# A change to a kernel

A Trainium2 kernel in raw Bass. Each change is traced through the code before it is run; then its result is given, and at the end why.

## The inputs

From the reference program:

~~~python
kernel_name = 'mk_prb_d2_jaxref_r8_79d5a0'
~~~

The reference program's inputs, by name, type and shape:

~~~text
L0_attn_hidden_states: float32 [1, 1024, 512]
L0_attn_Wq: float32 [512, 512]
L0_attn_Wkv: float32 [512, 32]
L0_attn_Wo: float32 [512, 512]
L0_ffn_qweight: int32 [8, 512, 16]
L0_ffn_lut4: float32 [512, 16]
L0_ffn_lut8: float32 [512, 256]
L0_ffn_bias: float32 [512]
L1_attn_wq: float32 [4096, 512]
L1_attn_wk: float32 [1024, 512]
L1_attn_wv: float32 [1024, 512]
L1_attn_wo: float32 [512, 4096]
L1_ffn_gate_w: float32 [1376, 512]
L1_ffn_up_w: float32 [1376, 512]
L1_ffn_down_w: float32 [512, 1376]
L1_ffn_gate_a: float32 [16, 512]
L1_ffn_gate_b: float32 [1376, 16]
L1_ffn_up_a: float32 [16, 512]
L1_ffn_up_b: float32 [1376, 16]
L1_ffn_down_a: float32 [16, 1376]
L1_ffn_down_b: float32 [512, 16]
~~~

## The kernel

This version passes the check below. Parts that the changes do not touch are left out, as marked.

~~~python
from contextlib import ExitStack
import concourse.bass as bass
from concourse import mybir
ALU = mybir.AluOpType
ACT = mybir.ActivationFunctionType
AX = mybir.AxisListType
F32 = mybir.dt.float32
F32R = mybir.dt.float32r
BF16 = mybir.dt.bfloat16
F16 = mybir.dt.float16
I32 = mybir.dt.int32
P = 128
S, D = 1024, 512
ST, DT, BLK = S // P, D // P, 512
NB = S // BLK
# ... lines 16 to 21 left out
QT = H0 * HD0 // P
NQ = QT * NB
QRING = 4
KPARTS = (0, 0, 1, 1, 2, 2, 0)
# ... lines 26 to 29 left out
H1, KV1, HD1 = 32, 8, 128
G1 = H1 // KV1
FH, RANK = 1376, 16
FT = -(-FH // P)
FLAST = FH - (FT - 1) * P
RS, RROWS = 32, 96
BEGIN = 2 * P
class Count:
    def __init__(self, sem):
        self.sem, self.n = sem, 0
    def inc(self, ins, by=1):
# ... lines 41 to 43 left out
def products(pe, out, left, right, first, last):
    (lh, ll), (rh, rl) = left, right
    pe.matmul(out, lh, rh, start=first, stop=False)
    pe.matmul(out, lh, rl, start=False, stop=False)
    return pe.matmul(out, ll, rh, start=False, stop=last)
# ... lines 49 to 54 left out
            "resid": sb("resid", [P, ST, D], F32),
            "xth": sb("xth", [P, DT, S], F32R),
            "xtl": sb("xtl", [P, DT, S], F32R),
# ... lines 58 to 72 left out
        def sem(n):
            return ctx.enter_context(nc.semaphore(name + n))
        self.x, self.xn, self.bank = keep["resid"], xn, bank
        self.xth, self.xtl, self.identf = keep["xth"], keep["xtl"], keep["identf"]
# ... lines 77 to 79 left out
        self.step = sem("norm_step")
        self.sd_ready = sem("sd_ready")
        self.xn_ready, self.turned = sem("xn_ready"), sem("turned")
        self.high_ready, self.low_ready = sem("high_ready"), sem("low_ready")
    def low(self, nc, dve, st):
        dve.wait_ge(self.turned, st + 1)
        dve.wait_ge(self.high_ready, st + 1)
        nc.vector.tensor_tensor(self.xtl[:, :, st * P:(st + 1) * P], self.bank(st).rearrange("p (c s) -> p c s", c=DT),
                                self.xth[:, :, st * P:(st + 1) * P].bitcast(F32), ALU.subtract).then_inc(self.low_ready, 1)
    def vector(self, nc, dve, arrived, meanwhile=lambda: None, lows=ST):
        step = Count(self.step)
# ... lines 91 to 135 left out
def interleave(main, side):
    out, at = [], 0
    for i, step in enumerate(main):
        out.append(step)
        want = (i + 1) * len(side) // len(main)
        out += side[at:want]
        at = want
    return out
def layer0(nc, a, keep):
    ctx = ExitStack()
    with ctx:
        def sb(name, shape, dt=F32):
            return ctx.enter_context(nc.sbuf_tensor(name, shape, dt))
        def sem(name):
            return ctx.enter_context(nc.semaphore(name))
        resid, xth, xtl = keep["resid"], keep["xth"], keep["xtl"]
        identf, identb, masku = keep["identf"], keep["identb"], keep["masku"]
        ps = ctx.enter_context(nc.psum_tensor("ps0", [P, 8, 512], F32))
        def bank(b):
            return ps[:, b % 8, :]
# ... lines 156 to 170 left out
        negm = sb("negm", [P, 2, H0])
# ... lines 172 to 190 left out
            def sbl(name, shape, dt=F32):
                return late.enter_context(nc.sbuf_tensor(name, shape, dt))
# ... lines 193 to 234 left out
        ACCB, TURNB = 6, 7
# ... lines 236 to 604 left out
        def _(dve):
# ... lines 606 to 750 left out
            def normalise(t, hg):
                u = hg + (HG0 * t - 1)
                dve.wait_ge(acc_turned, u + 1)
                src = ps[:, TURNB, 0:P].rearrange("p (h d) -> p h d", h=4)
# ... lines 755 to 770 left out
            def group(t, hg):
# ... lines 772 to 820 left out
            with dve.If(some > 0):
                step = Count(rare_step)
                dve.wait_ge(luth_in, 16)
                dve.wait_ge(x1_ready, ST)
                def chained(ins):
                    dve.wait_ge(rare_step, step.inc(ins))
# ... lines 827 to 837 left out
                base, per = step.n, 2 * DT + 1
# ... lines 839 to 900 left out
W_RING, RAW_RING = 3, 2
TILES = ST + 1
# ... lines 903 to 961 stand in the diff
        def sb(name, shape, dt=F32):
            return ctx.enter_context(nc.sbuf_tensor(name, shape, dt))
        def sem(name):
            return ctx.enter_context(nc.semaphore(name))
        resid, xth, xtl = keep["resid"], keep["xth"], keep["xtl"]
        identf, identb, masku = keep["identf"], keep["identb"], keep["masku"]
        ps = ctx.enter_context(nc.psum_tensor("ps1", [P, 8, 512], F32))
        def bank(b):
            return ps[:, b % 8, :]
        qth, qtl = sb("qth", [P, G1, S], F32R), sb("qtl", [P, G1, S], F32R)
        kth, ktl = sb("kth", [P, S], F32R), sb("ktl", [P, S], F32R)
        k0h, k0l = sb("k0h", [P, 2 * P], F32R), sb("k0l", [P, 2 * P], F32R)
# ... lines 974 to 979 left out
        cos, sin = (keep["raw"][:, 2 * i:2 * i + 2, :].rearrange("p b c -> p (b c)") for i in range(2))
        kscale, tscale = sb("kscale", [P, P]), sb("tscale", [P, P])
        negm, rowsum, rinv = sb("negm1", [P, NHEADS]), sb("rowsum", [P, NHEADS]), sb("rinv", [P, NHEADS])
        norm = Norm(nc, ctx, keep, "l1_", None, bank)
        with ExitStack() as early:
            norm.xn = early.enter_context(nc.sbuf_tensor("xn1", [P, ST, D], F32))
        with ExitStack() as late:
# ... lines 987 to 993 stand in the diff
        vth, vtl = (keep["rot"][:, 2 * NB * BLK:3 * NB * BLK].bitcast(F16)[:, i * S:(i + 1) * S] for i in range(2))
        const_in = sem("c1_in")
        raw_in = [sem(f"raw_in{i}") for i in range(RAW_RING)]
        w_split, w_high = sem("w_split"), sem("w_high")
# ... lines 998 to 1005 stand in the diff
        next_in = [sem(f"next_in{i}") for i in range(3)]
        cleared, waited = sem("cleared"), sem("waited")
        block = ctx.enter_context(nc.Block())
        first, more, final = first_steps(), group_steps(True), group_steps(False)
        CHUNKS = NCHUNK + G1
        def length(j):
            return PAIRS[j][0] + 1
        def head(n):
# ... lines 1014 to 1025 stand in the diff
            return ps[:, 2 * (n % 2):2 * (n % 2) + 2, :].rearrange("p b c -> p (b c)")
        def shift(t):
            return P if (t + 1) % (BLK // P) == 1 and t else 0
# ... lines 1029 to 1036 stand in the diff
                    step(s, g)
                    if late_step and i >= lag:
                        late_step(steps[i - lag], g)
                if late_step:
                    for s in steps[max(0, len(steps) - lag):]:
                        late_step(s, g)
            go(first, -1)
            with eng.Fori(0, KV1 - 1) as g:
# ... lines 1045 to 1054 stand in the diff
                r = k % RAW_RING
                src = a["w1"][g, c] if c < NCHUNK else a["wo1"][g, c - NCHUNK]
                sp.dma_start(raw[:, r, :], src).then_inc(raw_in[r], 16)
# ... lines 1058 to 1070 left out
            def turn_v(g):
                sp.wait_ge(vt_low, 2 * g + 2)
                sp.sem_inc(waited, 1)
                sp.wait_ge(av_unit, g * NUNIT + 1)
                sp.sem_inc(waited, 1)
# ... lines 1076 to 1105 stand in the diff
                    load_chunk(sp, a, keep["raw"], j, j, which, P, next_in[j])
            araw = keep["araw"]
# ... lines 1108 to 1113 left out
            for r in range(3):
                for which, name in enumerate(("gate", "up")):
                    sp.dma_start(keep["rot"][RS * r:RS * r + RANK, which * BEGIN:(which + 1) * BEGIN], a[name + "_b"][:, 0:BEGIN]).then_inc(next_in[2], 16)
            sp.wait_ge(next_in[0], 48)
            sp.wait_ge(next_in[1], 48)
            sp.wait_ge(next_in[2], 16 * 10)
# ... lines 1120 to 1125 stand in the diff
                    norm.tensor(nc, pe, range(EARLY, ST))
                    pe.wait_ge(norm.low_ready, ST)
                if f < 4:
                    if isinstance(g, int) and g == 0:
                        if f == 0:
# ... lines 1131 to 1147 stand in the diff
                j, i = divmod(n, 2)
                t, p = PAIRS[j]
                h = 2 * p + i
# ... lines 1151 to 1158 stand in the diff
                out = qk_banks(n)[:, shift(t):2 * BLK]
                cut = BLK - shift(t)
                for c0, c1 in ((0, min(cut, width)), (cut, width)):
# ... lines 1162 to 1166 left out
            def av(u, g):
                j, k = UNITS[u]
                t = PAIRS[j][0]
                if k == 0:
                    pe.wait_ge(o_low, g * NPAIR + max(1, j))
# ... lines 1172 to 1188 stand in the diff
            def step(s, g):
                kind, i = s
                if kind == "proj":
                    proj(i, g + 1)
                elif kind == "qk":
# ... lines 1194 to 1198 left out
                elif kind == "out":
                    out(i, g)
            pe.wait_ge(cleared, 2)
            walk(pe, step)
        @block.scalar
# ... lines 1204 to 1212 stand in the diff
                        act.wait_ge(v_turned, gg * 32)
                    for b in range(NB):
                        nc.scalar.activation(vth[:, b * BLK:(b + 1) * BLK], bank(2 + b), ACT.Copy, scale=vscale[:].bitcast(F32)).then_inc(vt_high, 1)
                elif kind == "av":
                    j, k = UNITS[i]
                    t, p = PAIRS[j]
                    if k + 2 > t:
# ... lines 1220 to 1223 left out
                        nc.scalar.activation(oth[:, ab, 2 * p:2 * p + 2, :], ps[:, 6 + j % 2, 0:2 * P].rearrange("p (h q) -> p h q", h=2),
                                             ACT.Copy, scale=vback[:, 1:2].bitcast(F32)).then_inc(o_high, 1)
            def late_step(s, g):
                kind, n = s
                if kind in ("qk", "qknext"):
# ... lines 1229 to 1239 stand in the diff
            dve.sem_inc(y_added, 1)
            dve.sem_inc(o_low, 1)
            dve.sem_inc(av_unit, 1)
            nc.vector.memset(k0h[:].bitcast(F32), 0.0).then_inc(cleared, 1)
            nc.vector.memset(k0l[:].bitcast(F32), 0.0).then_inc(cleared, 1)
# ... lines 1245 to 1248 left out
            def rope(f, g):
                gg = g + 1
                r = f if f < 2 else f - 2
                c = HD1 ** -0.5 if f >= 4 else 1.0
                dve.wait_ge(proj_filled, gg * NFILL + (f + 1))
# ... lines 1254 to 1267 stand in the diff
            def power_of_two(gg):
                def chained(ins, n):
                    ins.then_inc(v_step, 1)
                    dve.wait_ge(v_step, gg * V_STEPS + n)
# ... lines 1272 to 1277 left out
            def low_v(b, gg):
                dve.wait_ge(vt_high, gg * 2 + (b + 1))
                cols = slice(b * BLK, (b + 1) * BLK)
                nc.vector.scalar_tensor_tensor(out=vtl[:, cols], in0=bank(2 + b), scalar=vscale[:].bitcast(F32), in1=vth[:, cols],
                                               op0=ALU.mult, op1=ALU.subtract).then_inc(vt_low, 1)
# ... lines 1283 to 1289 stand in the diff
                elif kind == "proj":
# ... lines 1291 to 1294 left out
                elif kind in ("qk", "qknext"):
                    gg = g + 1 if kind == "qknext" else g
                    if kind == "qknext" and i == 0:
                        nc.vector.tensor_copy(vback[:, 1:2], vback[:, 0:1]).then_inc(v_step, 1)
                    t = PAIRS[i // 2][0]
                    dve.wait_ge(qk_filled, gg * NHEADS + (i + 1))
                    if t:
# ... lines 1302 to 1315 stand in the diff
                    t, p = PAIRS[j]
                    if k + 2 > t:
                        dve.wait_ge(o_high, g * NPAIR + (j + 1))
                        ab = j % 2
                        nc.vector.scalar_tensor_tensor(out=otl[:, ab, 2 * p:2 * p + 2, :], in0=ps[:, 6 + j % 2, 0:2 * P].rearrange("p (h q) -> p h q", h=2),
                                                       scalar=vback[:, 1:2].bitcast(F32), in1=oth[:, ab, 2 * p:2 * p + 2, :].bitcast(F32),
                                                       op0=ALU.mult, op1=ALU.subtract).then_inc(o_low, 1)
                elif kind == "out":
# ... lines 1324 to 1332 stand in the diff
                    nc.vector.reciprocal(rinv[:, n - 1:n + 1], rowsum[:, n - 1:n + 1]).then_inc(rinv_ready, 1)
                    dve.wait_ge(rinv_ready, gg * NHEADS + n)
                    nc.vector.tensor_scalar(rinv[:, n - 1:n + 1], rinv[:, n - 1:n + 1], float(1 << P_SHIFT), None, ALU.mult).then_inc(rinv_ready, 1)
            walk(dve, step, 2, late_step)
        @block.gpsimd
        def _(pool):
            def split(src, high, low, n):
                pool.sem_inc(waited, 1)
# ... lines 1341 to 1367 stand in the diff
                if kind == "w":
                    pool.wait_ge(raw_in[i % RAW_RING], gg * (8 * CHUNKS) + 16 * (i // RAW_RING + 1))
                    if i >= W_RING:
                        pool.wait_ge(proj_filled, gg * NFILL + NB * (i - W_RING + 1))
                    else:
                        pool.wait_ge(proj_filled, gg * NFILL)
                    split(raw[:, i % RAW_RING, :], wh[:, i % W_RING, :], wl[:, i % W_RING, :], gg * CHUNKS + (i + 1))
                elif kind == "wo":
                    k = NCHUNK + i
                    pool.wait_ge(raw_in[k % RAW_RING], g * (8 * CHUNKS) + 16 * (k // RAW_RING + 1))
# ... lines 1378 to 1394 stand in the diff
                nc.gpsimd.memset(keep["rot"][0:RROWS, 0:2 * BEGIN], 0.0).then_inc(cleared, 1)
            pool.wait_ge(cleared, 3)
            walk(pool, step, 2, late_step, clear_low_rank)
def load_chunk(sp, a, raw, j, par, which, n, arrived):
    k = 3 * par + which
    if which < 2:
        name = "gate" if which == 0 else "up"
        src = a[name + "_last"] if n < P else a[name + "_main"][j]
        sp.dma_start(raw[:, k, 0:DT * n], src).then_inc(arrived, 16)
    else:
        src = a["down_main"][j] if n == P else a["down_last"]
# ... lines 1406 to 1408 left out
HSLOTS = 4
FOLD_IN_GATE_UP, FOLD_IN_DOWN = {2: 3, 3: 4, 5: 6, 7: 8, 9: 10}, {0: 2, 1: 5, 2: 7, 3: 9}
def gated(nc, a, keep):
    ctx = ExitStack()
    with ctx:
        def sb(name, shape, dt=F32):
            return ctx.enter_context(nc.sbuf_tensor(name, shape, dt))
        def sem(name):
            return ctx.enter_context(nc.semaphore(name))
        resid, xth, xtl = keep["resid"], keep["xth"], keep["xtl"]
        ps = ctx.enter_context(nc.psum_tensor("ps2", [P, 8, 512], F32))
        raw, low0 = keep["raw"], keep["rot"]
# ... lines 1421 to 1425 left out
        REST, FP = FH - BEGIN, FT * P
        LW = 2 * REST + D
        arep = sb("arep", [P, 2 * DT + FT, RROWS])
        sta = sb("sta", [RROWS, 2 * D + FP], F32R)
        stb = sb("stb", [RROWS, 2 * BEGIN], F32R)
        lraw, stc = sb("lraw", [RROWS, LW]), sb("stc", [RROWS, LW], F32R)
        raw_in = [sem(f"raw2_in{i}") for i in range(6)]
# ... lines 1433 to 1439 stand in the diff
        down_filled, added, out_done = sem("down_filled"), sem("added"), sem("out2_done")
        block = ctx.enter_context(nc.Block())
        GU_COLS, DB_COLS = slice(0, 2 * REST), slice(2 * REST, LW)
        A_TILES = ((4, 0, 4), (5, 4, 8), (4, 8, 12), (5, 12, 16), (4, 16, 19))
# ... lines 1444 to 1473 left out
        def _(sp):
# ... lines 1475 to 1478 left out
            for r in range(3):
                band = slice(RS * r, RS * r + RANK)
# ... lines 1481 to 1491 left out
        def _(pe):
            def turn_a(i):
                bank, c0, c1 = A_TILES[i]
# ... lines 1495 to 1501 left out
            def fold(j, which):
# ... lines 1503 to 1505 left out
                out, n = fold_bank(j, which), rows(j)
# ... lines 1507 to 1522 stand in the diff
                n, par = rows(j), j % 2
                for b in range(NB):
# ... lines 1525 to 1549 left out
            def down(i, members):
# ... lines 1551 to 1554 left out
                for t in range(ST):
# ... lines 1556 to 1559 left out
                    for j in members:
                        n, slot = rows(j), j % HSLOTS
# ... lines 1562 to 1589 left out
        def _(act):
            nc.scalar.activation(*spread(0, 2 * DT), ACT.Copy).then_inc(gu_spread, 1)
            def high_a(i):
                bank, c0, c1 = A_TILES[i]
# ... lines 1594 to 1597 left out
            def high(j, which):
                f = 3 * j + which
                act.wait_ge(fold_added, f + 1)
                part_free(act, j, which)
                nc.scalar.activation(part_tile(HIGH, j, which), raw_tile(j, which), ACT.Copy).then_inc(w_high, 1)
# ... lines 1603 to 1609 left out
            def hidden(j):
                n = rows(j)
                for b in range(NB):
                    act.wait_ge(hid_made, 2 * j + (b + 1))
                    slot_free(act, j)
                    nc.scalar.activation(hidh[0:n, j % HSLOTS, b * BLK:(b + 1) * BLK], hid[0:n, b, :], ACT.Copy).then_inc(hid_high, 1)
            high(0, 0)
            high(0, 1)
# ... lines 1618 to 1624 stand in the diff
            hidden(0)
            high_a(4)
            high(1, 2)
# ... lines 1628 to 1631 left out
            for i in range(len(DOWN)):
# ... lines 1633 to 1636 left out
                if i in FOLD_IN_DOWN:
                    high(FOLD_IN_DOWN[i], 2)
                if i == 0:
                    high_tile(3)
# ... lines 1641 to 1649 stand in the diff
                part = sta[RS:2 * RS, c0 * P:c1 * P]
                nc.vector.tensor_tensor(part, ps[RS:2 * RS, bank, 0:(c1 - c0) * P], part.bitcast(F32), ALU.subtract).then_inc(a_low, 1)
            nc.vector.memset(lraw[:, DB_COLS], 0.0).then_inc(l_zero, 1)
            split_a(0)
            split_a(1)
            def add(j, which):
# ... lines 1656 to 1660 left out
            def hidden(j):
                n = rows(j)
                for b in range(NB):
# ... lines 1664 to 1668 left out
                    nc.vector.tensor_tensor(hid[0:n, b, :], ps[0:n, 2 * b + 1, :], sg[0:n, b, :], ALU.mult).then_inc(hid_made, 1)
            add(0, 0)
# ... lines 1671 to 1679 stand in the diff
                add(j, which)
# ... lines 1681 to 1688 stand in the diff
                        add(j, which)
# ... lines 1690 to 1703 left out
        def _(pool):
            def low(j, which):
                f = 3 * j + which
                pool.wait_ge(w_high, f + 1)
                part_free(pool, j, which)
                nc.gpsimd.tensor_tensor(part_tile(LOW, j, which), raw_tile(j, which), part_tile(HIGH, j, which).bitcast(F32), ALU.subtract).then_inc(w_split, 1)
            def hidden(j):
                n, slot = rows(j), j % HSLOTS
                for b in range(NB):
# ... lines 1713 to 1715 left out
                    cols = slice(b * BLK, (b + 1) * BLK)
# ... lines 1717 to 1736 left out
def _constants():
# ... lines 1738 to 1767 left out
    cos, sin = np.cos(angle).astype(np.float32), np.sin(angle).astype(np.float32)
# ... lines 1769 to 1771 left out
    kscale = np.tile(key_scale[None, :], (P, 1))
    tscale = np.where(pos[:, None] >= 35 + 72, key_scale[None, :], 1.0).astype(np.float32)
# ... lines 1774 to 1809 left out
~~~

## The check

Each version is built for the chip and then run in the instruction-level simulator with its race detector on. The run must end, and the outputs must be finite and agree with the reference within bounds. A version can fail by a data race, a semaphore race, a deadlock, NaN or inf, wrong values, a read of memory that it has not written, or a refusal by the build. The simulator fills memory that was never written with NaN and refuses most reads of bytes that still belong to an earlier tile.

## Change 1, to the kernel above

~~~diff
--- before.py
+++ after.py
@@ -903,59 +903,56 @@
 AHEAD, SPLIT_AHEAD = 4, 2
 NPAIR, NUNIT, NHEADS = len(PAIRS), len(UNITS), 2 * len(PAIRS)
 NCHUNK, NFILL = 2 + G1, NB * (2 + G1)
-ROT_STEPS = 4 + 9
 NTOK = len(PAIRS) // 2
 CARRIED = 2 * AHEAD
 P_SHIFT, V_SHIFT = 15, 12
 V_STEPS = 8
+TAIL = NPAIR - AHEAD
 def group_steps(more):
     main = [[] for _ in PAIRS]
     for u, (j, k) in enumerate(UNITS):
         main[j].append(("av", u))
-    out = [("wo", i) for i in range(G1)]
-    for j in range(NPAIR):
-        side = []
-        if j + AHEAD < NPAIR:
-            side += [("qk", 2 * (j + AHEAD)), ("qk", 2 * (j + AHEAD) + 1)]
+    steps = []
+    for j in range(TAIL):
+        side = [("split", j + SPLIT_AHEAD), ("qk", 2 * (j + AHEAD)), ("qk", 2 * (j + AHEAD) + 1)]
         q, r = divmod(j, 4)
         if r == 0 and q:
-            side.insert(0, ("out", 2 * q - 2))
-            side.insert(2, ("out", 2 * q - 1))
-        if j + SPLIT_AHEAD < NPAIR:
-            side.insert(0, ("split", j + SPLIT_AHEAD))
-        if more and 4 <= j < 4 + W_RING:
-            side.append(("w", j - 4))
-        if more and j >= NPAIR - 2:
-            half = NFILL // 2
-            for f in range((j - NPAIR + 2) * half, (j - NPAIR + 3) * half):
-                side.append(("proj", f))
-                if f % NB == NB - 1 and f // NB + W_RING < NCHUNK:
-                    side.append(("w", f // NB + W_RING))
-        out += interleave(main[j], side)
-    outs = [("out", NTOK - 2), ("out", NTOK - 1)]
-    return out + (change(outs) if more else outs)
-def change(outs=()):
-    nxt = [("qknext", n) for n in range(CARRIED)]
-    splits = [("splitnext", j) for j in range(SPLIT_AHEAD)]
-    outs = [[o] for o in outs] or [[], []]
-    return [("vturn", 0), *nxt[0:2], *outs[0], *nxt[2:4], *outs[1], nxt[4], splits[0], *nxt[5:8], splits[1]]
+            side.insert(1, ("out", 2 * q - 2))
+            side.insert(3, ("out", 2 * q - 1))
+        if j < G1:
+            side.append(("wo", j))
+        if more and G1 <= j < G1 + W_RING:
+            side.append(("w", j - G1))
+        steps += interleave(main[j], side)
+    a, b, c, d = main[TAIL:]
+    first_out, last_out = ("out", NTOK - 4), ("out", NTOK - 2)
+    second_out, final_out = ("out", NTOK - 3), ("out", NTOK - 1)
+    if not more:
+        steps += [("split", TAIL + 2), first_out, *a, ("split", TAIL + 3), second_out, *b, *c, *d]
+        return steps + [last_out, final_out]
+    steps += [("split", TAIL + 2), first_out, a[0], ("proj", 0), a[1], ("proj", 1), ("w", 3), *a[2:]]
+    steps += [("split", TAIL + 3), second_out, b[0], ("proj", 2), *b[1:], ("proj", 3), ("w", 4)]
+    steps += [*c, ("proj", 4), d[0], ("proj", 5), ("w", 5), *d[1:], ("proj", 6), ("proj", 7)]
+    return steps + change(last_out, final_out)
+def change(*outs):
+    score = [("qknext", n) for n in range(CARRIED)]
+    last_out, final_out = ([outs[0]], [outs[1]]) if outs else ([], [])
+    return [("vturn", 0), *last_out, score[0], ("proj", 8), ("proj", 9), score[1], ("proj", 10), score[2], ("proj", 11), score[3],
+            ("splitnext", 0), *final_out, score[4], score[5], ("splitnext", 1), score[6], score[7]]
 def first_steps():
-    out = [("w", c) for c in range(W_RING)]
-    for f in range(NFILL):
-        out.append(("proj", f))
-        if f % NB == NB - 1 and f // NB + W_RING < NCHUNK:
-            out.append(("w", f // NB + W_RING))
-    return out + change()
+    return [*(("w", c) for c in range(W_RING)), ("proj", 0), ("proj", 1), ("w", 3), ("proj", 2), ("proj", 3), ("w", 4),
+            ("proj", 4), ("proj", 5), ("w", 5), ("proj", 6), ("proj", 7), *change()]
+RING = [s for s in group_steps(True) if s[0] == "out" or (s[0] == "proj" and s[1] >= 4)]
 FIRST_TILE = [n for n in range(NHEADS) if PAIRS[n // 2][0] == 0]
 LAST_UNIT = {j: u for u, (j, _) in enumerate(UNITS)}
 def place(j):
     t, pair = PAIRS[j][0], j % 2
     first = PAIRS[j - 1][0] + 1 if pair else 0
     return 2 * P * first, 2 * P * (first + t + 1)
-def overlapped(j, ring):
+def overlapped(j):
     lo, hi = place(j)
-    before = range(max(0, j - 2 * ring - 1), j - 2 * ring + 2)
-    return [i for i in before if i < j and i // 2 == j // 2 - ring and place(i)[0] < hi and lo < place(i)[1]]
+    slot = 2 * ((j // 2 - 2) % (NPAIR // 2))
+    return [i for i in (slot, slot + 1) if place(i)[0] < hi and lo < place(i)[1]]
 def layer1(nc, a, keep):
     ctx = ExitStack()
     with ctx:
@@ -987,7 +984,8 @@
             def sbl(name, shape, dt=F32):
                 return late.enter_context(nc.sbuf_tensor(name, shape, dt))
             pexp = sbl("pexp", [P, 2, 2 * TILES * P])
-            ph, pl = sbl("ph", [P, 2 * TILES * P], F16), sbl("pl", [P, 2 * TILES * P], F16)
+            ph = sbl("ph", [P, 2, 2 * TILES * P], F16)
+            pl = pexp.bitcast(F16)
             pth, ptl = sbl("pth", [P, 2, 2 * TILES * P], F16), sbl("ptl", [P, 2, 2 * TILES * P], F16)
             oth, otl = sbl("oth", [P, 2, G1, P], F32R), sbl("otl", [P, 2, G1, P], F32R)
         rota, rotb = (keep["rot"][:, i * NB * BLK:(i + 1) * NB * BLK].rearrange("p (b c) -> p b c", b=NB) for i in range(2))
@@ -998,8 +996,8 @@
         proj_filled, rope_read = sem("proj_filled"), sem("rope_read")
         v_step, vt_high, vt_low, v_turned = (sem(n) for n in ("v_step", "vt_high", "vt_low", "v_turned"))
         rotated_ready, rot_step, kq_ready = sem("rotated_ready"), sem("rot_step"), sem("kq_ready")
-        qk_filled, max_step, max_ready, exp_ready, rinv_ready = (
-            sem(n) for n in ("qk_filled", "max_step", "max_ready", "exp_ready", "rinv_ready"))
+        swapped, turned_half, rot_high = sem("swapped"), sem("turned_half"), sem("rot_high")
+        qk_filled, max_ready, exp_ready, rinv_ready = (sem(n) for n in ("qk_filled", "max_ready", "exp_ready", "rinv_ready"))
         ph_ready, pl_ready, av_unit, out_filled = sem("ph_ready"), sem("pl_ready"), sem("av_unit"), sem("out_filled")
         p_turned = [sem(f"p_turned{i}") for i in range(4)]
         o_high, o_low, y_added = sem("o_high"), sem("o_low"), sem("y_added")
@@ -1014,12 +1012,17 @@
             j, i = divmod(n, 2)
             lo, hi = place(j)
             return slice(lo + i * (hi - lo) // 2, lo + (i + 1) * (hi - lo) // 2)
-        def pbuf(n):
-            return pexp[:, n // 4 % 2, head(n)]
-        def pair(j):
-            return slice(*place(j))
-        def turned(part, j):
-            return part[:, j // 2 % 2, pair(j)]
+        def of_head(part, n):
+            return part[:, n // 4 % 2, head(n)]
+        def of_pair(part, j):
+            return part[:, j // 2 % 2, slice(*place(j))]
+        def low_of_pair(j):
+            lo, hi = place(j)
+            return pl[:, j // 2 % 2, 2 * lo:lo + hi]
+        def low_of_head(n):
+            j, i = divmod(n, 2)
+            width = length(j) * P
+            return low_of_pair(j)[:, i * width:(i + 1) * width]
         def p_turns(j):
             return p_turned[j % 4]
         def qk_banks(n):
@@ -1029,8 +1032,13 @@
         def scores_of(n):
             t = PAIRS[n // 2][0]
             return qk_banks(n)[:, shift(t):shift(t) + (t + 1) * P]
-        def out_bank(o):
-            return 4 + o % 2
+        def ring_bank(kind, i):
+            return 4 + RING.index((kind, i)) % 2
+        def proj_bank(f):
+            return bank(f) if f < 4 else bank(ring_bank("proj", f))
+        def maxima_before(n):
+            return sum(m < n for m in FIRST_TILE)
+        NMAX = NHEADS + len(FIRST_TILE)
         def walk(eng, step, lag=0, late_step=None, before_last=lambda: None):
             def go(steps, g):
                 for i, s in enumerate(steps):
@@ -1045,10 +1053,17 @@
                 go(more, g)
             before_last()
             go(final, KV1 - 1)
+        def rotated_part(k_part, q_part, f):
+            cols = slice(f % NB * BLK, (f % NB + 1) * BLK)
+            return k_part[:, cols] if f < 2 else q_part[:, (f - 4) // NB, cols]
         def free_probabilities(eng, n, g):
-            before = overlapped(n // 2, 2)
-            if before:
-                eng.wait_ge(pl_ready, g * NHEADS + (2 * before[-1] + 2))
+            j = n // 2
+            if j >= 4:
+                for i in overlapped(j):
+                    eng.wait_ge(p_turns(i), g * (32 * (NPAIR // 4)) + 32 * (i // 4 + 1))
+            elif not isinstance(g, int):
+                for i in overlapped(j):
+                    eng.wait_ge(p_turns(i), g * (32 * (NPAIR // 4)))
         @block.sync
         def _(sp):
             def load(c, g, k):
@@ -1076,30 +1091,34 @@
                 sp.dma_start_transpose(vh[:], vth).then_inc(v_turned, 16)
                 sp.dma_start_transpose(vl[:], vtl).then_inc(v_turned, 16)
             def turn_pair(j, g):
-                before = overlapped(j, 2)
-                if before:
-                    sp.wait_ge(av_unit, g * NUNIT + (LAST_UNIT[before[-1]] + 2))
-                    sp.sem_inc(waited, 1)
+                if j >= 4:
+                    sp.wait_ge(av_unit, g * NUNIT + (LAST_UNIT[overlapped(j)[-1]] + 2))
+                else:
+                    sp.wait_ge(av_unit, g * NUNIT + 1)
+                sp.sem_inc(waited, 1)
                 sp.wait_ge(ph_ready, g * NHEADS + (2 * j + 2))
                 sp.sem_inc(waited, 1)
-                sp.dma_start_transpose(turned(pth, j).rearrange("p (c q) -> p c q", q=P), ph[:, pair(j)]).then_inc(p_turns(j), 16)
+                sp.dma_start_transpose(of_pair(pth, j).rearrange("p (c q) -> p c q", q=P), of_pair(ph, j)).then_inc(p_turns(j), 16)
                 sp.wait_ge(pl_ready, g * NHEADS + (2 * j + 2))
                 sp.sem_inc(waited, 1)
-                sp.dma_start_transpose(turned(ptl, j).rearrange("p (c q) -> p c q", q=P), pl[:, pair(j)]).then_inc(p_turns(j), 16)
+                sp.dma_start_transpose(of_pair(ptl, j).rearrange("p (c q) -> p c q", q=P), low_of_pair(j)).then_inc(p_turns(j), 16)
             def step(s, g):
+                kind, i = s
+                if kind == "vturn":
+                    turn_v(g + 1)
+                elif kind == "split":
+                    turn_pair(i, g)
+                elif kind == "splitnext":
+                    turn_pair(i, g + 1)
+            def late_step(s, g):
                 kind, i = s
                 if kind == "w":
                     load_behind(i, g + 1)
                 elif kind == "wo":
                     load_behind(NCHUNK + i, g)
-                elif kind == "vturn":
-                    turn_v(g + 1)
-                elif kind == "split":
-                    turn_pair(i, g)
-                elif kind == "splitnext":
-                    turn_pair(i, g + 1)
-            walk(sp, step)
+            walk(sp, step, 6, late_step)
             sp.wait_ge(rope_read, KV1 * 10)
+            sp.wait_ge(turned_half, KV1 * 10)
             sp.wait_ge(w_split, KV1 * CHUNKS)
             for j in range(2):
                 for which in range(3):
@@ -1120,6 +1139,22 @@
         @block.tensor
         def _(pe):
             norm.tensor(nc, pe, range(EARLY))
+            def ring_free(kind, i, g):
+                at = RING.index((kind, i))
+                last_group = kind == "out" and isinstance(g, int)
+                users = [u for u in RING if u[0] == "out"] if last_group and at >= 2 else RING
+                was, k = next(u for u in reversed([*users, *users[:users.index((kind, i))]]) if RING.index(u) % 2 == at % 2)
+                if at < 2:
+                    group = g if was == "proj" else g - 1
+                elif kind == was:
+                    group = g
+                else:
+                    group = g + 1 if kind == "out" else g - 1
+                if was == "out":
+                    if not isinstance(g, int) or kind == "out":
+                        pe.wait_ge(y_added, group * NTOK + (k + 2))
+                else:
+                    pe.wait_ge(swapped, group * 10 + (k - 1))
             def proj(f, g):
                 c, b = divmod(f, NB)
                 if isinstance(g, int) and g == 0 and f == 1:
@@ -1131,17 +1166,13 @@
                             pe.wait_ge(norm.low_ready, ST // NB)
                     else:
                         pe.wait_ge(exp_ready, g * NHEADS)
-                elif f < 6:
-                    pe.wait_ge(rope_read, g * 10 + (f - 3))
-                elif f < 8:
-                    pe.wait_ge(vt_low, g * 2 + (f - 5))
                 else:
-                    pe.wait_ge(rope_read, g * 10 + (f - 5))
+                    ring_free("proj", f, g)
                 if b == 0:
                     pe.wait_ge(w_split, g * CHUNKS + (c + 1))
                 for d in range(DT):
                     w = (wh[:, c % W_RING, d * P:(d + 1) * P], wl[:, c % W_RING, d * P:(d + 1) * P])
-                    last = products(pe, bank(f % 4), w, (xth[:, d, b * BLK:(b + 1) * BLK], xtl[:, d, b * BLK:(b + 1) * BLK]),
+                    last = products(pe, proj_bank(f), w, (xth[:, d, b * BLK:(b + 1) * BLK], xtl[:, d, b * BLK:(b + 1) * BLK]),
                                     d == 0, d == DT - 1)
                 last.then_inc(proj_filled, 1)
             def qk(n, g):
@@ -1151,8 +1182,10 @@
                 if n >= 2:
                     pe.wait_ge(exp_ready, g * NHEADS + (n - 1))
                 else:
-                    pe.wait_ge(rope_read, g * 10 + (8 + 2 * n))
-                    pe.wait_ge(vt_low, g * 2 + 2)
+                    if n == 0:
+                        pe.wait_ge(swapped, g * 10 + 2)
+                    else:
+                        pe.wait_ge(vt_low, g * 2 + 2)
                 pe.wait_ge(kq_ready, g * 10 + (2 * h + 4))
                 q = (qth[:, h, t * P:(t + 1) * P], qtl[:, h, t * P:(t + 1) * P])
                 width = (t + 1) * P
@@ -1172,17 +1205,17 @@
                     pe.wait_ge(p_turns(j), g * (32 * (NPAIR // 4)) + 32 * (j // 4 + 1))
                 if u == 0:
                     pe.wait_ge(v_turned, 32 * g + 32)
-                high, low = (turned(part, j).rearrange("p (i k q) -> p k i q", i=2, q=P) for part in (pth, ptl))
+                high, low = (of_pair(part, j).rearrange("p (i k q) -> p k i q", i=2, q=P) for part in (pth, ptl))
                 for kk in range(k, min(k + 2, t + 1)):
                     last = products(pe, ps[:, 6 + j % 2, 0:2 * P].rearrange("p (i q) -> p i q", i=2), (vh[:, kk, :], vl[:, kk, :]),
                                     (high[:, kk, :, :], low[:, kk, :, :]), kk == 0, kk == t)
                 last.then_inc(av_unit, 1)
             def out(o, g):
                 q, ab = divmod(o, 2)
-                pe.wait_ge(y_added, g * NTOK + max(1, o))
+                ring_free("out", o, g)
                 pe.wait_ge(o_low, g * NPAIR + (4 * q + 4 + ab))
                 pe.wait_ge(w_split, g * CHUNKS + CHUNKS)
-                b = out_bank(o)
+                b = ring_bank("out", o)
                 for h in range(G1):
                     last = products(pe, bank(b), (oth[:, ab, h, :], otl[:, ab, h, :]), (woh[:, h, :], wol[:, h, :]), h == 0, h == G1 - 1)
                 last.then_inc(out_filled, 1)
@@ -1204,9 +1237,27 @@
         def _(act):
             norm.scalar_sqrt(nc, act, False)
             norm.scalar_high(nc, act)
+            def swap(f, gg):
+                r = f if f < 2 else f - 2
+                act.wait_ge(rope_read, gg * 10 + (r + 1))
+                if r >= 2 or not isinstance(gg, int):
+                    act.wait_ge(kq_ready, gg * 10 + (r - 1))
+                c = HD1 ** -0.5 if f >= 4 else 1.0
+                src = proj_bank(f)
+                nc.scalar.activation(rotb[0:64, r % 2, :], src[64:128, :], ACT.Copy, scale=c)
+                nc.scalar.activation(rotb[64:128, r % 2, :], src[0:64, :], ACT.Copy, scale=c).then_inc(swapped, 1)
+            def high(f, gg):
+                r = f if f < 2 else f - 2
+                act.wait_ge(rotated_ready, gg * 10 + (r + 1))
+                act.wait_ge(qk_filled, gg * NHEADS)
+                if r == 0:
+                    act.wait_ge(rot_step, gg * 3 + 3)
+                nc.scalar.activation(rotated_part(kth, qth, f), rota[:, r % 2, :], ACT.Copy).then_inc(rot_high, 1)
             def step(s, g):
                 kind, i = s
-                if kind == "proj" and i == 4:
+                if kind == "proj" and i not in (2, 3):
+                    swap(i, g + 1)
+                elif kind == "proj" and i == 3:
                     gg = g + 1
                     act.wait_ge(v_step, gg * V_STEPS + V_STEPS - 1)
                     if not isinstance(gg, int):
@@ -1229,11 +1280,13 @@
                     gg = g + 1 if kind == "qknext" else g
                     j, i = divmod(n, 2)
                     t = PAIRS[j][0]
-                    act.wait_ge(max_ready, gg * NHEADS + (n + 1))
-                    src = scores_of(n) if t else pbuf(n)
+                    act.wait_ge(max_ready, gg * NMAX + (n + 1 + maxima_before(n + 1)))
+                    src = scores_of(n) if t else of_head(pexp, n)
                     if t:
                         free_probabilities(act, n, gg)
-                    nc.scalar.activation(pbuf(n), src, ACT.Exp, bias=negm[:, n:n + 1], accum_out=rowsum[:, n:n + 1]).then_inc(exp_ready, 1)
+                    nc.scalar.activation(of_head(pexp, n), src, ACT.Exp, bias=negm[:, n:n + 1], accum_out=rowsum[:, n:n + 1]).then_inc(exp_ready, 1)
+                elif kind == "proj" and n not in (2, 3):
+                    high(n, g + 1)
             walk(act, step, 2, late_step)
         @block.vector
         def _(dve):
@@ -1254,14 +1307,13 @@
                 if r >= 2 or not isinstance(gg, int):
                     dve.wait_ge(kq_ready, gg * 10 + (r - 1))
                 cols = slice(f % NB * BLK, (f % NB + 1) * BLK)
-                src = bank(f % 4)
-                nc.vector.scalar_tensor_tensor(out=rota[:, r % 2, :], in0=src, scalar=c, in1=cos[:, cols], op0=ALU.mult, op1=ALU.mult)
-                nc.vector.scalar_tensor_tensor(out=rotb[0:64, r % 2, :], in0=src[64:128, :], scalar=c, in1=sin[64:128, cols],
-                                               op0=ALU.mult, op1=ALU.mult)
-                nc.vector.scalar_tensor_tensor(out=rotb[64:128, r % 2, :], in0=src[0:64, :], scalar=c, in1=sin[0:64, cols],
+                nc.vector.scalar_tensor_tensor(out=rota[:, r % 2, :], in0=proj_bank(f), scalar=c, in1=cos[:, cols],
                                                op0=ALU.mult, op1=ALU.mult).then_inc(rope_read, 1)
+            def subtract_half(f, gg):
+                r = f if f < 2 else f - 2
                 dve.wait_ge(rope_read, gg * 10 + (r + 1))
-                nc.vector.tensor_tensor(rota[:, r % 2, :], rota[:, r % 2, :], rotb[:, r % 2, :], ALU.add).then_inc(rotated_ready, 1)
+                dve.wait_ge(turned_half, gg * 10 + (r + 1))
+                nc.vector.tensor_tensor(rota[:, r % 2, :], rota[:, r % 2, :], rotb[:, r % 2, :], ALU.subtract).then_inc(rotated_ready, 1)
             def largest(b, gg):
                 dve.wait_ge(proj_filled, gg * NFILL + (3 + b))
                 nc.vector.tensor_reduce(vmax[:, b:b + 1], bank(2 + b), AX.X, ALU.max, apply_absolute_value=True).then_inc(v_step, 1)
@@ -1283,7 +1335,7 @@
             def step(s, g):
                 kind, i = s
                 if kind == "proj" and i not in (2, 3):
-                    if i == 5:
+                    if i == 4:
                         low_v(0, g + 1)
                         low_v(1, g + 1)
                     rope(i, g)
@@ -1302,14 +1354,16 @@
                         nc.vector.tensor_reduce(negm[:, i:i + 1], scores_of(i), AX.X, ALU.max, negate=True).then_inc(max_ready, 1)
                     else:
                         free_probabilities(dve, i, gg)
-                        nc.vector.tensor_tensor(pbuf(i), scores_of(i), tscale[:], ALU.mult).then_inc(max_step, 1)
-                        dve.wait_ge(max_step, gg * 4 + FIRST_TILE.index(i) + 1)
-                        nc.vector.tensor_reduce(negm[:, i:i + 1], pbuf(i), AX.X, ALU.max, negate=True).then_inc(max_ready, 1)
+                        nc.vector.tensor_tensor(of_head(pexp, i), scores_of(i), tscale[:], ALU.mult).then_inc(max_ready, 1)
+                        dve.wait_ge(max_ready, gg * NMAX + (i + 1 + maxima_before(i)))
+                        nc.vector.tensor_reduce(negm[:, i:i + 1], of_head(pexp, i), AX.X, ALU.max, negate=True).then_inc(max_ready, 1)
                 elif kind in ("split", "splitnext"):
                     gg = g + 1 if kind == "splitnext" else g
                     for n in (2 * i, 2 * i + 1):
                         dve.wait_ge(ph_ready, gg * NHEADS + (n + 1))
-                        nc.vector.scalar_tensor_tensor(out=pl[:, head(n)], in0=pbuf(n), scalar=rinv[:, n:n + 1], in1=ph[:, head(n)],
+                        if n % 2:
+                            dve.wait_ge(pl_ready, gg * NHEADS + n)
+                        nc.vector.scalar_tensor_tensor(out=low_of_head(n), in0=of_head(pexp, n), scalar=rinv[:, n:n + 1], in1=of_head(ph, n),
                                                        op0=ALU.mult, op1=ALU.subtract).then_inc(pl_ready, 1)
                 elif kind == "av":
                     j, k = UNITS[i]
@@ -1324,9 +1378,11 @@
                     t = QUADS[i // 2][i % 2]
                     dve.wait_ge(out_filled, g * NTOK + (i + 1))
                     dve.wait_ge(y_added, g * NTOK + 1)
-                    nc.vector.tensor_tensor(resid[:, t, :], ps[:, out_bank(i), :], resid[:, t, :], ALU.add).then_inc(y_added, 1)
+                    nc.vector.tensor_tensor(resid[:, t, :], bank(ring_bank("out", i)), resid[:, t, :], ALU.add).then_inc(y_added, 1)
             def late_step(s, g):
                 kind, n = s
+                if kind == "proj" and n not in (2, 3):
+                    subtract_half(n, g + 1)
                 if kind in ("qk", "qknext") and n % 2 == 1:
                     gg = g + 1 if kind == "qknext" else g
                     dve.wait_ge(exp_ready, gg * NHEADS + (n + 1))
@@ -1341,27 +1397,32 @@
                 nc.gpsimd.tensor_scalar(high, src, 1.0, 1.0, ALU.mult, ALU.mult).then_inc(w_high, 1)
                 pool.wait_ge(w_high, n)
                 nc.gpsimd.tensor_tensor(low, src, high.bitcast(F32), ALU.subtract).then_inc(w_split, 1)
-            def rotated(f, gg):
+            def half(f, gg):
                 r = f if f < 2 else f - 2
-                base = 0 if r == 0 else 4 + (r - 1)
                 if r == 0:
                     pool.wait_ge(const_in, 64)
-                pool.wait_ge(rotated_ready, gg * 10 + (r + 1))
+                pool.wait_ge(swapped, gg * 10 + (r + 1))
+                pool.sem_inc(waited, 1)
+                cols = slice(f % NB * BLK, (f % NB + 1) * BLK)
+                nc.gpsimd.tensor_tensor(rotb[:, r % 2, :], rotb[:, r % 2, :], sin[:, cols], ALU.mult).then_inc(turned_half, 1)
+            def first_keys(gg):
+                sums = rota[:, 0, 0:P]
+                pool.wait_ge(rotated_ready, gg * 10 + 1)
                 pool.wait_ge(qk_filled, gg * NHEADS)
-                sums = rota[:, r % 2, :]
-                def chained(ins, n):
-                    ins.then_inc(rot_step, 1)
-                    pool.wait_ge(rot_step, gg * ROT_STEPS + (base + n))
-                cols = slice(f % NB * BLK, (f % NB + 1) * BLK)
+                pool.sem_inc(waited, 1)
+                nc.gpsimd.tensor_scalar(k0h[:, 0:P], sums, 1.0, 1.0, ALU.mult, ALU.mult).then_inc(rot_step, 1)
+                pool.wait_ge(rot_step, gg * 3 + 1)
+                nc.gpsimd.tensor_tensor(k0l[:, 0:P], sums, k0h[:, 0:P].bitcast(F32), ALU.subtract).then_inc(rot_step, 1)
+                pool.wait_ge(rot_step, gg * 3 + 2)
+                nc.gpsimd.tensor_tensor(sums, sums, kscale[:], ALU.mult).then_inc(rot_step, 1)
+            def low(f, gg):
+                r = f if f < 2 else f - 2
                 if r == 0:
-                    pool.sem_inc(waited, 1)
-                    chained(nc.gpsimd.tensor_scalar(k0h[:, 0:P], sums[:, 0:P], 1.0, 1.0, ALU.mult, ALU.mult), 1)
-                    chained(nc.gpsimd.tensor_tensor(k0l[:, 0:P], sums[:, 0:P], k0h[:, 0:P].bitcast(F32), ALU.subtract), 2)
-                    chained(nc.gpsimd.tensor_tensor(sums[:, 0:P], sums[:, 0:P], kscale[:], ALU.mult), 3)
-                high, low = (kth[:, cols], ktl[:, cols]) if r < 2 else (qth[:, (r - 2) // NB, cols], qtl[:, (r - 2) // NB, cols])
+                    first_keys(gg)
+                pool.wait_ge(rot_high, gg * 10 + (r + 1))
                 pool.sem_inc(waited, 1)
-                chained(nc.gpsimd.tensor_scalar(high, sums, 1.0, 1.0, ALU.mult, ALU.mult), 4 if r == 0 else 1)
-                nc.gpsimd.tensor_tensor(low, sums, high.bitcast(F32), ALU.subtract).then_inc(kq_ready, 1)
+                nc.gpsimd.tensor_tensor(rotated_part(ktl, qtl, f), rota[:, r % 2, :], rotated_part(kth, qth, f).bitcast(F32),
+                                        ALU.subtract).then_inc(kq_ready, 1)
             def step(s, g):
                 kind, i = s
                 gg = g + 1
@@ -1378,17 +1439,17 @@
                     pool.wait_ge(y_added, g * NTOK + 1)
                     split(raw[:, k % RAW_RING, :], woh[:, i, :], wol[:, i, :], g * CHUNKS + (k + 1))
                 elif kind == "proj" and i not in (2, 3):
-                    rotated(i, gg)
+                    half(i, gg)
             def late_step(s, g):
                 kind, n = s
                 if kind in ("qk", "qknext") and n % 2 == 1:
                     gg = g + 1 if kind == "qknext" else g
-                    for j in overlapped(n // 2, 1):
-                        pool.wait_ge(p_turns(j), gg * (32 * (NPAIR // 4)) + 32 * (j // 4 + 1))
                     pool.wait_ge(rinv_ready, gg * NHEADS + (n + 1))
                     pool.sem_inc(waited, 1)
-                    nc.gpsimd.tensor_scalar(ph[:, head(n - 1)], pbuf(n - 1), rinv[:, n - 1:n], 1.0, ALU.mult, ALU.mult).then_inc(ph_ready, 1)
-                    nc.gpsimd.tensor_scalar(ph[:, head(n)], pbuf(n), rinv[:, n:n + 1], 1.0, ALU.mult, ALU.mult).then_inc(ph_ready, 1)
+                    for m in (n - 1, n):
+                        nc.gpsimd.tensor_scalar(of_head(ph, m), of_head(pexp, m), rinv[:, m:m + 1], 1.0, ALU.mult, ALU.mult).then_inc(ph_ready, 1)
+                elif kind == "proj" and n not in (2, 3):
+                    low(n, g + 1)
             def clear_low_rank():
                 pool.wait_ge(rotated_ready, KV1 * 10)
                 pool.wait_ge(kq_ready, KV1 * 10)
@@ -1433,7 +1494,7 @@
         l_zero, l_in = sem("l_zero"), [sem(f"l_in{i}") for i in range(2)]
         gu_spread, down_spread = sem("gu_spread"), sem("down_spread")
         a_turned, a_high, a_low = sem("a_turned"), sem("a_high"), sem("a_low")
-        b_high, b_low, db_high, db_low, gu_high, gu_low = (sem(n) for n in ("b_high", "b_low", "db_high", "db_low", "gu_high", "gu_low"))
+        b_parts, db_parts, gu_parts = (sem(n) for n in ("b_parts", "db_parts", "gu_parts"))
         fold_filled, fold_added = sem("fold_filled"), sem("fold_added")
         w_high, w_split = sem("w2_high"), sem("w2_split")
         gu_filled, silu_done, hid_made, hid_high, hid_low = (sem(n) for n in ("gu_filled", "silu_done", "hid_made", "hid_high", "hid_low"))
@@ -1507,16 +1568,16 @@
                 if which < 2:
                     pe.wait_ge(a_low, which + 1)
                     if j < 2:
-                        pe.wait_ge(b_low, 1)
+                        pe.wait_ge(b_parts, 2)
                         b = stb[:, which * BEGIN + j * P:which * BEGIN + j * P + n]
                     else:
-                        pe.wait_ge(gu_low, 1)
+                        pe.wait_ge(gu_parts, 2)
                         b = stc[:, which * REST + (j - 2) * P:which * REST + (j - 2) * P + n]
                     for c in range(DT):
                         last = pe.matmul(out[:, c * n:(c + 1) * n], sta[:, which * D + c * P:which * D + (c + 1) * P], b, start=True, stop=True)
                 else:
                     pe.wait_ge(a_low, 2 + j // 4 + 1)
-                    pe.wait_ge(db_low, 1)
+                    pe.wait_ge(db_parts, 2)
                     last = pe.matmul(out, sta[:, 2 * D + j * P:2 * D + j * P + n], stc[:, DB_COLS], start=True, stop=True)
                 last.then_inc(fold_filled, 1)
             def gate_up(j, between=()):
@@ -1618,7 +1679,7 @@
             high_a(2)
             high_a(3)
             act.wait_ge(l_in[1], 16 * 6)
-            nc.scalar.activation(stc[:, GU_COLS], lraw[:, GU_COLS], ACT.Copy).then_inc(gu_high, 1)
+            nc.scalar.activation(stc[:, GU_COLS], lraw[:, GU_COLS], ACT.Copy).then_inc(gu_parts, 1)
             silu(0)
             for j, which in ((0, 2), (1, 0), (1, 1)):
                 high(j, which)
@@ -1641,9 +1702,9 @@
         @block.vector
         def _(dve):
             band = slice(2 * RS, RROWS)
-            nc.vector.tensor_copy(stb[:], low0[0:RROWS, 0:2 * BEGIN]).then_inc(b_high, 1)
-            dve.wait_ge(b_high, 1)
-            nc.vector.tensor_tensor(stb[band, :], low0[band, 0:2 * BEGIN], stb[band, :].bitcast(F32), ALU.subtract).then_inc(b_low, 1)
+            nc.vector.tensor_copy(stb[:], low0[0:RROWS, 0:2 * BEGIN]).then_inc(b_parts, 1)
+            dve.wait_ge(b_parts, 1)
+            nc.vector.tensor_tensor(stb[band, :], low0[band, 0:2 * BEGIN], stb[band, :].bitcast(F32), ALU.subtract).then_inc(b_parts, 1)
             def split_a(i):
                 bank, c0, c1 = A_TILES[i]
                 dve.wait_ge(a_high, i + 1)
@@ -1671,9 +1732,9 @@
             add(0, 1)
             nc.vector.memset(lraw[:, GU_COLS], 0.0).then_inc(l_zero, 1)
             dve.wait_ge(l_in[0], 16 * 3)
-            nc.vector.tensor_copy(stc[:, DB_COLS], lraw[:, DB_COLS]).then_inc(db_high, 1)
-            dve.wait_ge(db_high, 1)
-            nc.vector.tensor_tensor(stc[band, DB_COLS], lraw[band, DB_COLS], stc[band, DB_COLS].bitcast(F32), ALU.subtract).then_inc(db_low, 1)
+            nc.vector.tensor_copy(stc[:, DB_COLS], lraw[:, DB_COLS]).then_inc(db_parts, 1)
+            dve.wait_ge(db_parts, 1)
+            nc.vector.tensor_tensor(stc[band, DB_COLS], lraw[band, DB_COLS], stc[band, DB_COLS].bitcast(F32), ALU.subtract).then_inc(db_parts, 1)
             split_a(2)
             split_a(3)
             for j, which in ((0, 2), (1, 0), (1, 1)):
@@ -1681,8 +1742,8 @@
             hidden(0)
             split_a(4)
             add(1, 2)
-            dve.wait_ge(gu_high, 1)
-            nc.vector.tensor_tensor(stc[band, GU_COLS], lraw[band, GU_COLS], stc[band, GU_COLS].bitcast(F32), ALU.subtract).then_inc(gu_low, 1)
+            dve.wait_ge(gu_parts, 1)
+            nc.vector.tensor_tensor(stc[band, GU_COLS], lraw[band, GU_COLS], stc[band, GU_COLS].bitcast(F32), ALU.subtract).then_inc(gu_parts, 1)
             def add_tile(j):
                 if j < FT:
                     for which in range(2):
~~~

### Trace

1. Hunks, in order.
 - Step lists: `TAIL`, rewritten `group_steps`, `change`, `first_steps`; new `RING`; `overlapped(j)` without the ring argument.
 - Buffers: `ph` gets two slots, `pl = pexp.bitcast(F16)`.
 - Semaphores: new `swapped`, `turned_half`, `rot_high`; `max_step` merged into `max_ready`.
 - Helpers: `of_head`, `of_pair`, `low_of_pair`, `ring_bank`, `proj_bank`, `free_probabilities`.
 - SP: `turn_pair`, loads as late steps with lag 6, a `turned_half` wait at the end.
 - PE: `ring_free`, banks 4/5 for projections 4 to 11, new waits in `qk`.
 - ACT: `swap`, `high`. DVE: `rope`, `subtract_half`, low halves. Pool: `half`, `first_keys`, `low`.
 - Gated part: `b_parts`, `db_parts`, `gu_parts`.

2. Ring order. The names imply NPAIR 16, NTOK 8, NFILL 12, TAIL 12. `RING` is o0..o5 (0-5), p4..p7 (6-9), o6 (10), p8..p11 (11-14), o7 (15). Banks alternate 4, 5 by index.

3. Does `ring_free` name the right last user? In the loop p4 follows o4: `y_added` g*8+6, and one initial plus five outs is 6. p6 follows p4: `swapped` +3, r=2 gives 3. o6 follows p6 of group g+1: +5. p8 follows p7: +6. p9 follows o6: g*8+8. o7 follows p10: +9. o0 follows p11 with `group = g`: +10. o1 follows o7: (g-1)*8+9. All match.

4. First group: p9 skips its wait because `was == "out"` and g is an int, yet p6 used bank 4 there. PE has already waited at p8 for `swapped` 6, and ACT swaps p6 before p7, so bank 4 is drained. o1 of group 0 waits only for 1, but o0 before it waited for `swapped` 10, covering p10 in bank 5. In the last group the filtered list gives o6 after o4 and o7 after o5. The DVE read of each bank is covered too, since `swap` waits for `rope_read`.

5. Banks 0-3: proj 0 waits `exp_ready, g * NHEADS`; score 0 takes banks 0/1 after `swapped` +2; score 1 takes 2/3 after `vt_low` +2. Both are enough.

6. Is the rotation value kept? Before: rotb[0:64] = x[64:128]*sin[64:128], then ADD. Now rotb[0:64] = x[64:128]*sin[0:64], then subtract. They agree when the halves of `sin` have opposite signs, as rotation requires; the old form added both, so its table had them signed. The table lines are left out, but old and new are each consistent with that. The scale `c` remains in both ACT copies and in `rota`. The first ACT copy has no increment; the Trainium skill (PSUM page) calls the ScalarE queue strict FIFO, and the second copy follows it on that queue with `then_inc`.

7. Reuse of rota/rotb slot r%2: `rope` and `swap` wait `kq_ready` r-1, which is `low` of r-2. `low` follows `rot_high` (ACT read), which follows `rotated_ready` (DVE read of rotb). `first_keys` scales rota before `high` 0 through `rot_step` gg*3+3. `high` waits `qk_filled` gg*32 before replacing keys and queries. Closed.

8. `pl` inside `pexp`. A pair at floats lo..hi has fp16 elements 2lo..lo+hi, thus bytes 4lo..4lo+2(hi-lo), which is the first head's float area. Even head: output bytes [0,2w) over input [0,4w), written behind the read. The Trainium skill's VectorE page warns of overlap only in 2-port modes; this instruction has two SBUF tensor inputs, so the second port is taken. Odd head: writes [2w,4w) of the even head's area after `pl_ready` n. Pool's reads of pexp are finished by `ph_ready` n+1, n+2. No overwritten value is needed later. Space is unchanged: ph grows by 4608 bytes and pl's 4608 go.

9. Who stops a new exp from hitting ph/pl still being transposed? `free_probabilities` waits on `p_turns(i)` 32*(i//4+1), both DMAs. j=8 gives slot 4: pairs 4, 5. j=0 with a loop g gives pairs 12, 13 and gg*128, the full count. Gg=0 has no earlier reader. The new ph write follows through exp and `rinv_ready`. The same-parity pair always overlaps, so p_turned[j%4] never has pair j and j+4 in flight together.

10. `turn_pair`: j=4 waits for the last overlapping unit +2; j<4 waits g*NUNIT+1, all of the earlier group, with one initial increment. Counts match.

11. Deadlock from lag 6? In first_steps w4 is index 8, so its late step comes at i=14, after the `vturn` step. `vturn` needs `vt_low` 2, made in DVE's p4 step before its rope; that needs ACT's p3 and chunks 0-3. Pool blocked at w4 has already done half(p0), half(p1) and low(p0), low(p1). It opens. w5's late step is at 17, before `splitnext` at 23.

12. Middle trip: wo0 ends block 0 at X and its late step is at X+6. Pool's ph for qk9 comes after wo0, and `split` 4 needs it. Block 1 has four side steps plus at least one unit, so block 2 starts at X+6 with an av and split 4 is at X+7 or later. It opens. w0 in block 4 has at least that spacing. In the tail, split 15 needs ph of qk31, issued by Pool before w3.

13. Change order: rope p9 (r 7) waits kq 6, low of p7, two steps after p7; rope p10 waits kq 7 from low(p8) at its lag step; score 4 and 5 need kq 8 and 10, both behind p11's late step at `splitnext` 0. No cycle.

14. `max_ready`: each tile-0 head adds two; ACT waits n+1+maxima_before(n+1), DVE the intermediate i+1+maxima_before(i). Exact. `gu_parts`: ACT makes 1, DVE waits 1 and makes 2, PE waits 2. The other two are one-engine chains. At the end `turned_half` 80 protects `sin` from the raw loads.

15. Weighing: `pexp.bitcast` is called on the handle, and PAIRS/UNITS, `load_behind` and the oth guard are left out; none is shown to fail. The riskiest new access is the fp16 low half written over live exp values, closed by `ph_ready`, `pl_ready` and `p_turns`. The forecast is that the check will be passed.

Verdict before the run: it passes the check (chance of passing: 77 in 100).

### Result

The version passed the check. It also gave the right result on a Trainium2 chip.

## Why change 1 passed

A near version failed with a data race:

~~~text
PsumBankConflict: PSUM bank conflict (core 0): DVE READ(ps1) and the earlier Activation READ(ps1) both use PSUM bank 0, partitions 0-31, and nothing orders them: the earlier instruction is Activation instruction #395 and engine DVE is only synchronized with Activation instructions through #393.
Prior Instruction I-9315 : ACT Activation out=[dt.float32@rot_set+197632:[[3072, 64], [1, 512]]] in=[dt.float32@ps1_set:[[4096, 64], [1, 512]], 0, 1, 0] func=ActivationFunctionType.Copy  update:S[swapped]++1
[cut]
~~~

From that version to this one (the hunks that bear on the fault; 3 others are left out):

~~~diff
--- before.py
+++ after.py
@@ -1142,14 +1142,17 @@
             def ring_free(kind, i, g):
                 at = RING.index((kind, i))
-                was, k = RING[at - 2]
-                if at < 2 or was == kind:
+                last_group = kind == "out" and isinstance(g, int)
+                users = [u for u in RING if u[0] == "out"] if last_group and at >= 2 else RING
+                was, k = next(u for u in reversed([*users, *users[:users.index((kind, i))]]) if RING.index(u) % 2 == at % 2)
+                if at < 2:
+                    group = g if was == "proj" else g - 1
+                elif kind == was:
                     group = g
                 else:
-                    group = g if kind == "out" else g - 1
+                    group = g + 1 if kind == "out" else g - 1
                 if was == "out":
                     if not isinstance(g, int) or kind == "out":
                         pe.wait_ge(y_added, group * NTOK + (k + 2))
                 else:
-                    pe.wait_ge(rope_read, group * 10 + (k - 1))
                     pe.wait_ge(swapped, group * 10 + (k - 1))
             def proj(f, g):
@@ -1181,5 +1184,4 @@
                 else:
                     if n == 0:
-                        pe.wait_ge(rope_read, g * 10 + 2)
                         pe.wait_ge(swapped, g * 10 + 2)
                     else:
@@ -1238,5 +1240,5 @@
             def swap(f, gg):
                 r = f if f < 2 else f - 2
-                act.wait_ge(proj_filled, gg * NFILL + (f + 1))
+                act.wait_ge(rope_read, gg * 10 + (r + 1))
                 if r >= 2 or not isinstance(gg, int):
                     act.wait_ge(kq_ready, gg * 10 + (r - 1))
~~~

The change makes two engines read each rotary projection bank. DVE's `rope` reads `proj_bank(f)` for the cosine product, and ACT's new `swap` reads the same bank for the two half copies. The easiest break is both reads at once.

The line that prevents it is `act.wait_ge(rope_read, gg * 10 + (r + 1))`. ACT starts only after DVE's read has incremented `rope_read`. In the near version `swap` waited on `proj_filled`, the same condition as `rope`, so nothing ordered the two reads.

The message fits: a DVE read and Activation #395 both use bank 0, and the printed Activation is the second copy, with `update:S[swapped]++1`. The DVE instruction is not named. It is likely `rope`'s `scalar_tensor_tensor` for f = 0, since `proj_bank(0)` is `bank(0)`.

The deciding rule is on the skill's PSUM page: ScalarE and VectorE reads of one bank and quadrant at once collide, reads against reads included. The message reports a breach of it.

The same line makes `swapped` imply that DVE's read is finished. PE may therefore refill a bank on `swapped` alone, in `ring_free` and in `qk` for n == 0, where the near version also waited on `rope_read`.

The trace in hindsight. The forecast was right. The step nearest the cause is 4, which quotes that "`swap` waits for `rope_read`", but only to free banks for PE. No step asks whether ACT and DVE may read one bank together, and step 15 ranks the fp16 overlay as riskiest. Steps 2, 9, 12 and 13 rest on the left-out `PAIRS` and `UNITS`, steps 11 and 12 also on the left-out `load_behind`, and step 6 on the left-out `sin` table. The passing run and chip result settle the doubts about the sign of `sin`, `pexp.bitcast` and a slot deadlock for this program.

To carry over. When a change moves part of a PSUM read to a second engine, check that one engine's read waits for the other's completion, not merely for the matmul that filled the bank, because two reads of one bank and quadrant also collide.
